# A change to a kernel

A Trainium2 kernel in Tile. Each change is traced through the code before it is run; then its result is given, and at the end why.

## The inputs

From the reference program:

~~~python
kernel_name = 'mk_macaron_d1_jaxref_r8_a7ddfe'
_drawn_inputs = setup_inputs
def setup_inputs(seed: int=0):
    np.random.seed(seed)
    _w = jnp.asarray
    def _L0_attn_setup():
        import jax, jax.numpy as jnp
        import numpy as np
        H = 32
        DN = 128
        DR = 64
        DV = 128
        DQ = DN + DR
        HID = 512
        NEG_INF = -1e+30
        key = jax.random.key(seed)
        k0, k1, k2, k3 = jax.random.split(key, 4)
        B, S = (4, 128)
        hidden_states = jax.random.normal(k0, (B, S, HID), dtype=jnp.float32)
        wq = jax.random.normal(k1, (HID, H * DQ), dtype=jnp.float32) * 0.02
        wkv = jax.random.normal(k2, (HID, H * (DN + DV) + DR), dtype=jnp.float32) * 0.02
        wo = jax.random.normal(k3, (H * DV, HID), dtype=jnp.float32) * 0.02
        return {'hidden_states': hidden_states, 'wq': wq, 'wkv': wkv, 'wo': wo}
    _L0_attn_in = _L0_attn_setup()
    def _L0_ffn_setup():
        import jax, jax.numpy as jnp
        import numpy as np
        BATCH, SEQ, D = (2, 256, 512)
        K, TOPK, RANK = (64, 16, 16)
        ALPHA = 32.0
        SCALING = ALPHA / RANK
        key = jax.random.key(seed)
        k1, k2, k3, k4 = jax.random.split(key, 4)
        x = jax.random.normal(k1, (BATCH, SEQ, D), dtype=jnp.float32)
        A = jax.random.normal(k2, (K, RANK, D), dtype=jnp.float32) * 0.02
        B = jax.random.normal(k3, (K, D, RANK), dtype=jnp.float32) * 0.02
        Wr = jax.random.normal(k4, (K, D), dtype=jnp.float32) * 0.02
        return {'x': x, 'A': A, 'B': B, 'Wr': Wr}
    _L0_ffn_in = _L0_ffn_setup()
    _d = {'L0_attn_hidden_states': _L0_attn_in['hidden_states'], 'L0_attn_wq': _L0_attn_in['wq'], 'L0_attn_wkv': _L0_attn_in['wkv'], 'L0_attn_wo': _L0_attn_in['wo'], 'L0_ffn_A': _L0_ffn_in['A'], 'L0_ffn_B': _L0_ffn_in['B'], 'L0_ffn_Wr': _L0_ffn_in['Wr']}
    _x0 = _d['L0_attn_hidden_states']
    _d['L0_attn_hidden_states'] = jax.random.normal(jax.random.fold_in(jax.random.key(seed), 1), (4, 256, 512), dtype=_x0.dtype)
    del _x0
    return _d
def setup_inputs(seed=0):
    import zlib
    import numpy as np
    out = dict(_drawn_inputs(seed))
    spreads = {}
    factors = {'L0_attn_wq': 4.189, 'L0_ffn_A': 2.73, 'L0_ffn_Wr': 2.896}
    for name, (base, spread) in spreads.items():
        noise = np.random.default_rng([zlib.crc32(name.encode()), seed]).standard_normal(out[name].shape)
        drawn = base * np.exp(spread * noise) if base else spread * noise
        out[name] = jnp.asarray(drawn.astype(out[name].dtype))
    for name, factor in factors.items():
        out[name] = (out[name] * factor).astype(out[name].dtype)
    return out
~~~

## The kernel

This version passes the check below. Parts that the changes do not touch are left out, as marked.

~~~python
from contextlib import ExitStack
import concourse.bass as bass
import concourse.tile as tile
from concourse import mybir
from concourse._compat import with_exitstack
from concourse.masks import make_identity
F32 = mybir.dt.float32
AF = mybir.ActivationFunctionType
ALU = mybir.AluOpType
AX = mybir.AxisListType
P = 128
B, S, D = 4, 256, 512
N = B * S
NT = N // P
DC = D // P
H, DN, DR, DV = 32, 128, 64, 128
DQ = DN + DR
HG = 2
NG = H // HG
E, R = 64, 16
KR = E * R
KC = KR // P
SCALE = DQ ** -0.5
EPS = 1e-5
MASKED = -1e30
TAKEN = -3e38
# ... lines 27 to 38 left out
):
    nc = tc.nc
    const = ctx.enter_context(tc.tile_pool(name="const", bufs=1))
    small = ctx.enter_context(tc.tile_pool(name="small", bufs=4))
    scratch = ctx.enter_context(
        tc.tile_pool(name="scratch", bufs=1, space=bass.MemoryType.DRAM)
    )
    turning = ctx.enter_context(
        tc.tile_pool(name="turning", bufs=3, space=bass.MemoryType.DRAM)
    )
    xscope = ctx.enter_context(ExitStack())
    xpool = xscope.enter_context(tc.tile_pool(name="xop", bufs=1))
    vpool = xscope.enter_context(tc.tile_pool(name="wv", bufs=1))
    ps_mm = ctx.enter_context(tc.tile_pool(name="ps_mm", bufs=5, space=bass.MemoryType.PSUM))
    ps_s = ctx.enter_context(tc.tile_pool(name="ps_s", bufs=1, space=bass.MemoryType.PSUM))
    ps_t = ctx.enter_context(tc.tile_pool(name="ps_t", bufs=2, space=bass.MemoryType.PSUM))
    x = const.tile([P, NT, D], F32, tag="x", name="x")
    def load_x(ts):
        for t in ts:
            nc.sync.dma_start(x[:, t, :], x_in[t * P : (t + 1) * P, :])
    load_x((0, 1))
    wr_sb = const.tile([P, DC, E], F32, tag="wr", name="wr_sb")
    nc.sync.dma_start(wr_sb, wr_t.rearrange("(c p) e -> p c e", p=P))
    ident = const.tile([P, P], F32, tag="ident", name="ident")
    make_identity(nc, ident)
    eps = const.tile([P, 1], F32, tag="eps", name="eps")
    nc.gpsimd.memset(eps, EPS)
    warm = const.tile([P, 1], F32, tag="warm", name="warm")
    nc.scalar.activation(warm, eps, AF.Sqrt)
    zeros = const.tile([P, P], F32, tag="zeros", name="zeros")
    nc.vector.memset(zeros, 0.0)
    idle = ps_s.tile([P, 512], F32, tag="s", name="idle")
    for _ in range(14):
        nc.tensor.matmul(idle[:, 0:P], lhsT=zeros, rhs=zeros, start=True, stop=True)
    def norm_stats(ts, name):
        n = len(ts)
        mv = small.tile([P, n, 2], F32, tag="mv", name=f"mv_{name}")
        for j, t in enumerate(ts):
            st = small.tile([P, nc.vector.BN_STATS_DIM], F32, tag="st", name=f"st_{name}_{t}")
            tc.keep_in_program_order(nc.vector.bn_stats(out=st, in_=x[:, t, :]))
            nc.vector.bn_aggr(out=mv[:, j, :], in_=st)
        std = small.tile([P, n], F32, tag="std", name=f"std_{name}")
        nc.scalar.activation(std, mv[:, :, 1], AF.Sqrt, bias=eps)
        minus = small.tile([P, n], F32, tag="minus", name=f"minus_{name}")
        nc.scalar.mul(minus, mv[:, :, 0], -1.0)
        rstd = small.tile([P, n], F32, tag="rstd", name=f"rstd_{name}")
        nc.vector.reciprocal(rstd, std)
        bias = small.tile([P, n], F32, tag="bias", name=f"bias_{name}")
# ... lines 87 to 89 left out
    def normed(pool, ts, name, made=None):
        made = made or [pool.tile([P, D], F32, tag="xn", name=f"xn_{name}_{t}") for t in ts]
        for t, xn, (rstd, bias) in zip(ts, made, norm_stats(ts, f"{name}_{ts[0]}")):
            nc.scalar.activation(xn, x[:, t, :], AF.Identity, bias=bias, scale=rstd)
        return made
    def turned_x(xn, name):
        pt = ps_t.tile([P, DC, P], F32, tag="pt", name=f"ptx_{name}")
        for c in range(DC):
            nc.tensor.transpose(pt[:, c, :], xn[:, c * P : (c + 1) * P], ident)
        return pt
    STEPS = (
# ... lines 101 to 108 left out
    STEPS_LATE = (
# ... lines 110 to 117 left out
    READS = (
        (0, 0, 0), (1, 1, 0), (0, 1, 0), (0, 1, 1), (1, 1, 1), (0, 0, 1), (1, 0, 0), (1, 1, 2)
    )
    LAST = (3, 4, 5, 6)
    def left_sums(eng, s, a11, a12, a21, a22, *of, pinned=False, between=None):
        s3 = s[3] if len(s) > 3 else a21
        r11, r12, r21, r22 = of or (a11, a12, a21, a22)
        for to, a, b, op in (
            (s[0], r21, r22, ALU.add),
            (s[1], s[0], r11, ALU.subtract),
            (s[2], r12, s[1], ALU.subtract),
            (s3, r11, r21, ALU.subtract),
        ):
# ... lines 131 to 135 left out
        return {"M1": a11, "M2": a12, "M3": s[2], "M4": a22, "M5": s[0], "M6": s[1], "M7": s3}
    def right_sums(eng, t, b11, b12, b21, b22, late=None, pinned=False):
        right, pieces = right_pieces(t, b11, b12, b21, b22)
        late = late or eng
        for piece, on in zip(pieces, (eng, eng, late, late)):
            made = piece(on)
            if pinned:
                tc.keep_in_program_order(made)
                pinned = False
        return right
    def right_pieces(t, b11, b12, b21, b22):
        sums = ((b12, b12, b11), (t[0], b22, b12), (t[1], t[0], b11), (t[2], b21, t[0]))
        pieces = [lambda eng, of=of: eng.tensor_tensor(*of, ALU.subtract) for of in sums]
        return (
            {"M1": b11, "M2": b21, "M3": b22, "M4": t[2], "M5": b12, "M6": t[0], "M7": t[1]},
            pieces,
        )
    def seven(product, read, name, steps=STEPS):
        banks = {}
        for m, b, first, reads in steps:
            if first:
                banks[b] = ps_mm.tile([P, 512], F32, tag="mm", name=f"{name}_{b}")
            product(m, banks[b], first)
            for r in reads:
                read(r, banks[b])
            yield
    def take(steps, n):
        for _ in range(n):
            next(steps, None)
    A_AT = {"M5": 0, "M6": 1, "M7": 2, "M4": 3}
    A_GIVEN = {"M1": (0, 0), "M2": (1, 0), "M3": (1, 1)}
    kept_a = scratch.tile([P, 4, 2, 512], F32, tag="kept_a", name="kept_a")
    kept_b = scratch.tile([P, 4, 4, 256], F32, tag="kept_b", name="kept_b")
    a_v = a_t.rearrange("(c p) k -> p c k", p=P)
    b_v = b_t.rearrange("(c p) d -> p c d", p=P)
    def a_block(k, n):
        return slice(2 * k, 2 * k + 2), slice(512 * n, 512 * n + 512)
    def b_block(k, n):
        return slice(4 * k, 4 * k + 4), slice(256 * n, 256 * n + 256)
    def load_experts(scope, name, side, eng, between):
        pool = scope.enter_context(
            tc.tile_pool(name=f"{name}_w", bufs=1, side=side, reuse_waits="tile")
        )
        b_sb = pool.tile([P, KC, D], F32, tag="b", name=f"b_{name}")
        bt = pool.tile([P, 3, 4, 256], F32, tag="bt", name=f"bt_{name}")
        a_sb = pool.tile([P, DC, KR], F32, tag="a", name=f"a_{name}")
        at = pool.tile([P, 3, 2, 512], F32, tag="at", name=f"at_{name}")
# ... lines 183 to 194 left out
        def keep():
            nc.sync.dma_start(kept_a[:, 0], a_of[1])
            nc.sync.dma_start(kept_a[:, 1:4].rearrange("p t c k -> p (t c k)"), at.rearrange("p t c k -> p (t c k)"))
            nc.sync.dma_start(kept_b[:, 0], b_of[1])
            nc.sync.dma_start(kept_b[:, 1:4].rearrange("p t c d -> p (t c d)"), bt.rearrange("p t c d -> p (t c d)"))
# ... lines 200 to 204 left out
    def load_kept(pool, of, m):
        kept, view, block, shape = (
            (kept_a, a_v, a_block, [P, 2, 512]) if of == "a" else (kept_b, b_v, b_block, [P, 4, 256])
        )
        to = pool.tile(shape, F32, tag=f"{of}_{m}", name=f"{of}_f2_{m}", bufs=1)
        if m in A_GIVEN:
            c, e = block(*A_GIVEN[m])
            nc.sync.dma_start(to, view[:, c, e])
        else:
            nc.sync.dma_start(to, kept[:, A_AT[m]])
        return to
    def ffn(name, pairs, a_sums, b_sums, after, late, aside=None):
        with ExitStack() as scope:
            work = scope.enter_context(
                tc.tile_pool(name=f"{name}_work", bufs=2, side="right", reuse_waits="tile")
            )
            def gates(n, ps):
                sc = work.tile([P, E], F32, tag="sc", name=f"sc_{n}")
                nc.vector.tensor_copy(sc, ps[:, 0:E])
                top = work.tile([P, 8], F32, tag="top", name=f"top_{n}")
                nc.vector.max(out=top, in_=sc)
                left = work.tile([P, E], F32, tag="left", name=f"left_{n}")
# ... lines 227 to 229 left out
                top2 = work.tile([P, 8], F32, tag="top2", name=f"top2_{n}")
                nc.vector.max(out=top2, in_=left)
                left2 = work.tile([P, E], F32, tag="left2", name=f"left2_{n}")
# ... lines 233 to 235 left out
                nmax = work.tile([P, 1], F32, tag="nmax", name=f"nmax_{n}")
# ... lines 237 to 239 left out
                gate = work.tile([P, E], F32, tag="gate", name=f"gate_{n}", bufs=4)
                den = work.tile([P, 1], F32, tag="den", name=f"den_{n}")
# ... lines 242 to 244 left out
                rden = work.tile([P, 1], F32, tag="rden", name=f"rden_{n}")
# ... lines 246 to 248 left out
            def prepare(pair):
# ... lines 250 to 252 left out
                xt = work.tile([P, 2, DC, P], F32, tag="fxT", name=f"fxT_{n}")
# ... lines 254 to 256 left out
                xs = work.tile([P, 4, 2, P], F32, tag="fxs", name=f"fxs_{n}")
# ... lines 258 to 269 left out
                for i, t in enumerate(pair):
                    ps = ps_mm.tile([P, 512], F32, tag="mm", name=f"pr_{name}_{t}")
# ... lines 272 to 281 left out
            def hidden(pair, left, hgs):
                n = f"{name}_{pair[0]}"
                hg = hgs[pair] = work.tile([P, 2, KR], F32, tag="hg", name=f"hg_{n}")
                def product(m, ps, first):
                    for c in range(2):
                        nc.tensor.matmul(
                            ps,
                            lhsT=left[m][:, c, :],
                            rhs=a_right[m][:, c, :],
                            start=first and c == 0,
                            stop=c == 1,
                            skip_group_check=True,
                        )
                def read(r, ps):
                    i, j, adds = READS[r]
                    to = hg[:, i, j * 512 : (j + 1) * 512]
                    if adds == 1:
                        nc.vector.tensor_tensor(to, to, ps, ALU.add)
                    elif adds:
                        nc.vector.tensor_copy(to, ps)
                    else:
                        nc.scalar.copy(to, ps)
# ... lines 304 to 307 left out
            def gated(hg, gate, pinned):
                ek = E // 2
                for j in range(2):
                    for i in range(2):
                        to = hg[:, i, j * 512 : (j + 1) * 512].rearrange("p (e r) -> p e r", r=R)
                        of = gate[i][:, j * ek : (j + 1) * ek].unsqueeze(2)
                        made = nc.gpsimd.tensor_tensor(
                            to, to, of.to_broadcast([P, ek, R]), ALU.mult
                        )
                        if pinned:
                            tc.keep_in_program_order(made)
            def turned(pair, hg):
                n = f"{name}_{pair[0]}"
                hgT = work.tile([P, 2, KC, P], F32, tag="hgT", name=f"hgT_{n}")
                hs = work.tile([P, 3, 4, P], F32, tag="hs", name=f"hs_{n}", bufs=1)
                s1, s2, s4 = (hs[:, i] for i in range(3))
                a11, a12, a21, a22 = (hgT[:, i, j : j + 4] for i in range(2) for j in (0, 4))
                for i, j in ((0, 0), (1, 0), (1, 1), (0, 1)):
                    pool, tag = (ps_t, "pt") if i or j else (ps_s, "s")
                    pt = pool.tile([P, 4, P], F32, tag=tag, name=f"pth_{n}_{i}_{j}")
# ... lines 328 to 344 left out
                def product(m, ps, first):
                    for c in range(4):
                        nc.tensor.matmul(
                            ps[:, 0:256],
                            lhsT=left[m][:, c, :],
                            rhs=b_right[m][:, c, :],
                            start=first and c == 0,
                            stop=c == 3,
                            skip_group_check=True,
                        )
                def read(r, ps):
                    i, j, _ = READS[r]
                    to = x[:, pair[i], j * 256 : (j + 1) * 256]
                    nc.vector.tensor_tensor(to, to, ps[:, 0:256], ALU.add)
# ... lines 359 to 415 left out
    OUTER = {"M1": 0, "M2": 1, "M7": 2, "M4": 3, "M5": 4, "M3": 5, "M6": 6}
    INNER = {"M1": 0, "M2": 1, "M7": 2, "M4": 3, "M5": 4, "M6": 5, "M3": 6}
    xop = [xpool.tile([P, 7, S], F32, tag=f"x{o}", name=f"xop_{o}") for o in range(7)]
    early = [xop[o][:, 6] for o in (6, 5)]
    def inner_sums(o, eng, between=None):
        blocks = [xop[o][:, i] for i in range(4)]
        if o < 2:
            blocks[2] = early[o]
        left_sums(
            eng,
            [xop[o][:, i] for i in (4, 5, 6, 2)],
            *blocks,
            pinned=o > 1,
            between=between,
        )
    def last_outer():
        for of, i in ((early[1], 2), (xop[1][:, 3], 3)):
            tc.keep_in_program_order(
                nc.gpsimd.tensor_tensor(xop[5][:, i], of, xop[6][:, i], ALU.subtract)
            )
# ... lines 436 to 466 left out
    def right_sums_of(p):
        tiles = {}
        def load():
            w = tiles["w"] = opool.tile([P, HG, 512], F32, tag="w", name=f"wo_{p}", bufs=1)
            nc.sync.dma_start(w, wo_v[:, p * HG : (p + 1) * HG, :])
        def one(i):
            w = tiles["w"]
            if i == 0:
                tiles["t"] = opool.tile([P, 3, 256], F32, tag="t", name=f"to_{p}", bufs=1)
            t = [tiles["t"][:, k] for k in range(3)]
            b11, b12, b21, b22 = (
                w[:, k, n * 256 : (n + 1) * 256] for k in range(2) for n in range(2)
            )
            to, a, b = ((b12, b12, b11), (t[0], b22, b12), (t[1], t[0], b11), (t[2], b21, t[0]))[i]
            nc.gpsimd.tensor_tensor(to, a, b, ALU.subtract)
        def keep():
            to = kept_right[p // 4][:, p % 4]
            nc.sync.dma_start(to[:, 0], tiles["w"][:, 0, 256:512])
            nc.sync.dma_start(to[:, 1:4], tiles["t"])
        return load, [lambda i=i: one(i) for i in range(4)], keep
    def two_levels(pool, bufs, name, blocks):
# ... lines 488 to 490 left out
        def made(m):
            t[m] = pool.tile([P, 7, P], F32, tag="w", name=f"{name}_{m}", bufs=bufs)
            right[m] = {n: t[m][:, i] for n, i in inner.items()}
            if m == "M1":
                right["M7"] = right["M1"]
            return t[m]
        def load(m):
            made(m)
            for i, view in enumerate(blocks(*at[m])):
                nc.sync.dma_start(t[m][:, i : i + 3 : 2], view)
        def less(to, a, b):
            return nc.gpsimd.tensor_tensor(to, a, b, ALU.subtract)
        def plain(m):
            return t[m][:, 0:4]
# ... lines 505 to 516 left out
    FIRST_SUMS = ("T", "M1", "M2", "M6o", "M6", "M5", "M3", "M4o")
    weights = {}
    def begin_qk(p):
        weights["qk", p] = two_levels(
            qkpool,
            7,
            f"wqk_{p}",
            lambda k, n: [view[:, 2 * k : 2 * k + 2, p * HG + n, 0:DN] for view in (wq_v, wk_v)],
        )
    def begin_v(k):
        weights["v", k] = two_levels(
            vpool,
            6,
            f"wv_{k}",
            lambda c, n: [wv_v[:, 2 * c : 2 * c + 2, (2 * k + n) * HG + j] for j in range(HG)],
        )
    def load_all(key):
        for m in ("M1", "M5", "M2", "M3"):
            weights[key][1](m)
    def sum_all(key, pinned=False):
        sums = weights[key][2]
        for name in FIRST_SUMS:
            for one in sums[name]:
                made = one()
                if pinned:
                    tc.keep_in_program_order(made)
                    pinned = False
    with ExitStack() as scope:
        experts = load_experts(
            scope, "f1", "right", nc.vector, lambda i: load_x(range(4, NT) if i else (2, 3))
        )
        begin_v(0)
        load_all(("v", 0))
        first_layer = ffn(
# ... lines 551 to 554 left out
            late=True,
            aside=lambda: sum_all(("v", 0), True),
        )
        take(first_layer, 3)
        experts[2]()
    def right_pool(scope, name):
        return scope.enter_context(
            tc.tile_pool(name=name, bufs=2, side="right", reuse_waits="tile")
        )
# ... lines 564 to 569 left out
    mask = pairs.tile([P, 3, P], F32, tag="mask", name="mask", bufs=1)
    nc.gpsimd.memset(mask, 0.0)
    for blk in (0, 2):
        nc.gpsimd.affine_select(
# ... lines 574 to 576 left out
            fill=MASKED,
            base=0,
            pattern=[[-1, P]],
            channel_multiplier=1,
# ... lines 581 to 583 left out
    BLOCK = ((0, 3), (1, 2))
    def chain(*parts):
        for part in parts:
            yield from part
    def make_qk(p):
        if p >= NG:
            return
        right = weights["qk", p][0]
        dst = qks[p] = pairs.tile([P, 4, 2, 512], F32, tag="qk", name=f"qk_{p}")
        def part(blocks, r):
            i, j, _ = READS[r]
            return dst[:, blocks, j, i * S : (i + 1) * S]
        def stage(ms, read, name):
            def product(n, ps, first):
                for i, m in enumerate(ms):
                    nc.tensor.matmul(
                        ps[:, i * S : (i + 1) * S],
                        lhsT=right[m][n],
                        rhs=xop[OUTER[m]][:, INNER[n]],
                        start=first and i == 0,
                        stop=True,
                        skip_group_check=True,
                    )
            def read_all(r, ps):
                read(r, ps[:, 0 : len(ms) * S].rearrange("p (m s) -> p m s", s=S))
            yield from seven(product, read_all, f"pqk_{p}_{name}")
        one, base = slice(1, 2), slice(3, 4)
        def add(to, of, ps):
            nc.vector.tensor_tensor(to, of, ps, ALU.add)
        def m1(r, ps):
            to = part(base, r)
            if READS[r][2]:
                add(to, to, ps)
            else:
                nc.scalar.copy(to, ps)
        def onto_copy(blocks):
            def read(r, ps):
                to = part(blocks, r)
                add(to, to if READS[r][2] else part(base, r).to_broadcast(to.shape), ps)
            return read
        def onto(blocks):
            def read(r, ps):
                to = part(blocks, r)
                add(to, to, ps if ps.shape == to.shape else ps.to_broadcast(to.shape))
            return read
        def m47(r, ps):
            two = part(slice(2, 3), r)
            if READS[r][2]:
                both = part(slice(1, 3), r)
                add(both, both, ps)
            else:
                nc.scalar.copy(part(one, r), ps[:, 0:1])
                add(two, part(base, r), ps[:, 1:2])
            if r in LAST:
                nc.gpsimd.tensor_tensor(part(one, r), part(one, r), two, ALU.add)
        yield from stage(("M1",), m1, "a")
        if p > 0:
# ... lines 641 to 643 left out
        else:
            yield from stage(("M2",), onto_copy(slice(0, 1)), "n")
            yield from stage(("M6",), onto(base), "o")
        yield from stage(("M4", "M7"), m47, "c")
        yield from stage(("M5",), onto(slice(2, 4)), "d")
        if p < 2:
            begin_qk(p + 1)
            load_all(("qk", p + 1))
            sum_all(("qk", p + 1), p == 0)
        yield from stage(("M3",), onto(base), "e")
    vbuf = pairs.tile([P, 6, HG, 512], F32, tag="v", name="vbuf", bufs=1)
    def v_of(p, j, t):
        k, n = divmod(p, 2)
        half, t = divmod(t, 4)
        slot = 2 + 2 * (k % 2) + half if n else half
        return vbuf[:, slot, j, t * P : (t + 1) * P]
    def v_stages(k):
# ... lines 661 to 663 left out
        u = 2 + 2 * (k % 2)
        def stage(ms, read, name, behind=None):
            def product(n, ps, first):
                for i, m in enumerate(ms):
                    for t in range(2):
                        nc.tensor.matmul(
                            ps[:, i * S + t * P : i * S + (t + 1) * P],
                            lhsT=xop[OUTER[m]][:, INNER[n], t * P : (t + 1) * P],
                            rhs=right[m][n],
                            start=first and i == 0 and t == 0,
                            stop=True,
                            skip_group_check=True,
                        )
            def read_all(r, ps):
                i, j, adds = READS[r]
                def part(slots):
                    return vbuf[:, slots, j, i * S : (i + 1) * S]
                of = ps[:, 0 : len(ms) * S].rearrange("p (m s) -> p m s", s=S)
                read(part, adds, of, r)
            yield from seven(product, read_all, f"pv_{k}_{name}")
            if behind is not None:
                behind()
        one, two, second = slice(u, u + 1), slice(u + 1, u + 2), slice(1, 2)
        def add(to, of, ps):
            nc.vector.tensor_tensor(to, of, ps, ALU.add)
        def m1(part, adds, ps, r):
            if adds:
                add(part(one), part(one), ps)
            else:
                nc.scalar.copy(part(one), ps)
        def onto_copy(slots):
            def read(part, adds, ps, r):
                to = part(slots)
                add(to, to if adds else part(one).to_broadcast(to.shape), ps)
            return read
        def onto(slots):
            def read(part, adds, ps, r):
                to = part(slots)
                add(to, to, ps if ps.shape == to.shape else ps.to_broadcast(to.shape))
            return read
        def m47(part, adds, ps, r):
            if adds:
                both = part(slice(1, u + 2, u))
                add(both, both, ps)
            else:
                nc.scalar.copy(part(second), ps[:, 0:1])
                add(part(two), part(one), ps[:, 1:2])
            if r in LAST:
                nc.gpsimd.tensor_tensor(part(second), part(second), part(two), ALU.add)
        return {
            "M1": stage(("M1",), m1, "a", weights["v", k][2]["T3"][0] if k == 1 else None),
            "M2": stage(("M2",), onto_copy(slice(0, 1)), "n"),
            "M6": stage(("M6",), onto(one), "o"),
            "M2M6": stage(("M2", "M6"), onto_copy(slice(0, u + 1, u)), "b"),
            "M4M7": stage(("M4", "M7"), m47, "c"),
            "M5": stage(("M5",), onto(slice(u, u + 2)), "d"),
            "M3": stage(("M3",), onto(one), "e"),
        }
    v_by = {}
# ... lines 723 to 736 left out
    LEFT_AT = {"M1": 0, "M7": 1, "M2": 2, "M4": 3, "M5": 4, "M6": 5, "M3": 6}
    RIGHT_AT = {"M5": 0, "M6": 1, "M7": 2, "M4": 3}
    GIVEN = {"M1": (0, 0), "M2": (1, 0), "M3": (1, 256)}
    kept_left = [
        scratch.tile([P, 4, 7, 512], F32, tag=f"left_{k}", name=f"left_{k}") for k in range(NG // 4)
    ]
    kept_right = [
        scratch.tile([P, 4, 4, 256], F32, tag=f"right_{k}", name=f"right_{k}") for k in range(NG // 4)
    ]
    def keep_first(p):
        nc.sync.dma_start(kept_left[p // 4][:, p % 4, 0], attns[p][:, 0, 0:512])
    def left_sums_of(p):
        tiles = {}
        a11, a21, a12, a22 = (attns[p][:, j, h * 512 : (h + 1) * 512] for j in range(2) for h in range(2))
        eng = nc.vector if p == NG - 1 else nc.gpsimd
        to = kept_left[p // 4][:, p % 4]
        def one(i):
            if i == 0:
                tiles["s"] = hold.tile([P, 3, 512], F32, tag="so", name=f"so_{p}", bufs=1)
            s = [tiles["s"][:, k] for k in range(3)]
            o, a, b, op = (
                (s[0], a21, a22, ALU.add),
                (s[1], s[0], a11, ALU.subtract),
                (s[2], a12, s[1], ALU.subtract),
                (a21, a11, a21, ALU.subtract),
            )[i]
            eng.tensor_tensor(o, a, b, op)
        def keep(parts):
            blocks = attns[p].rearrange("p j (h t) -> p (j h) t", h=2)
            for i in parts:
                nc.sync.dma_start(to[:, i], blocks[:, i] if i < 4 else tiles["s"][:, i - 4])
        return [lambda i=i: one(i) for i in range(4)], keep
    def keep_last(p):
        blocks = attns[p].rearrange("p j (h t) -> p (j h) t", h=2)
        nc.sync.dma_start(kept_left[p // 4][:, p % 4, 2:4], blocks[:, 2:4])
    outer = {}
    OUT_ORDER = ("M1", "M2", "M6", "M5", "M3", "M7", "M4")
    IN_ORDER = ("M1", "M2", "M6", "M5", "M7", "M3", "M4")
    stream = {}
    def out_products():
        operands, tiles = {}, {}
        L_AT = {"M1": 0, "M7": 1, "M2": 2, "M4": 3, "M5": 4, "M6": 5, "M3": 6}
        R_AT = {"M1": 0, "M5": 1, "M2": 2, "M3": 3, "M6": 4, "M7": 5, "M4": 6}
        SUMS = (
            (0, (4, 1, 3, ALU.add)),
            (1, (1, 1, 0, ALU.subtract)),
            (0, (5, 4, 0, ALU.subtract)),
# ... lines 784 to 789 left out
        def from_dram(k, g):
            m, of = OUT_ORDER[k // 4], k % 4
            of_g = slice(2 * g, 2 * g + 2)
            left = kept_left[of][:, of_g, LEFT_AT[m]]
            if m in GIVEN:
                h, d = GIVEN[m]
                h += 8 * of + 4 * g
                return left, wo_v[:, h : h + 3 : 2, d : d + 256]
            return left, kept_right[of][:, of_g, RIGHT_AT[m]]
        def load_first(g, bufs=7):
            of_l, of_r = from_dram(0, g)
            if g == 0:
                free = [
                    qkpool.tile([P, 7, P], F32, tag="w", name=f"o_first_{i}", bufs=bufs)
# ... lines 804 to 814 left out
        def sums_first(g):
            for side, (to, a, b, op) in SUMS:
                for part in tiles[0, g][2:3] if side else tiles[0, g][0:2]:
                    nc.vector.tensor_tensor(part[:, to], part[:, a], part[:, b], op)
                yield
        def load(k, groups=(0, 1)):
            m, of = OUT_ORDER[k // 4], k % 4
            if 0 in groups:
                pool, n = (outer["pool"], 1) if k > 6 and k % 4 == 3 else (stream["pool"], 3)
                tiles[k] = (
                    pool.tile([P, 2, 7, S], F32, tag="l", name=f"ol_{m}_{of}", bufs=n),
                    pool.tile([P, 2, 7, P], F32, tag="r", name=f"or_{m}_{of}", bufs=n),
# ... lines 827 to 832 left out
        def sums(k, groups=slice(0, 2)):
            for side, (to, a, b, op) in SUMS:
                of = tiles[k][side][:, groups]
                nc.vector.tensor_tensor(of[:, :, to], of[:, :, a], of[:, :, b], op)
                yield
        def operand(k, n, g, t):
            cols = slice(t * P, (t + 1) * P)
            if k == 0:
                parts = tiles[0, g]
                return parts[t][:, L_AT[n]], parts[2][:, R_AT[n]]
            left, right = tiles[k]
            return left[:, g, L_AT[n], cols], right[:, g, R_AT[n]]
        def block(i, j):
            return x[:, 4 * i : 4 * i + 4, j * 256 : (j + 1) * 256]
        def read(m, banks):
            if m == "M1":
                y = outer["pool"].tile([P, 4, 256], F32, tag="u", name="yu", bufs=1)
                outer["u"] = y
            else:
                y = outer["pool"].tile([P, 4, 256], F32, tag="y", name=f"y_{m}", bufs=1)
# ... lines 853 to 860 left out
            )
            def add(to, of, more):
                nc.vector.tensor_tensor(to, of, more, ALU.add)
            nc.scalar.copy(y22, acc["M1"])
# ... lines 865 to 888 left out
        def accumulators(k):
            pools = (ps_t, ps_mm, ps_t, ps_s) if k % 8 else 4 * (ps_mm,)
            tags = {ps_t: "pt", ps_mm: "mm", ps_s: "s"}
            return [
                pool.tile([P, 512], F32, tag=tags[pool], name=f"po_{OUT_ORDER[k // 4]}_{i}")
                for i, pool in enumerate(pools)
            ]
# ... lines 896 to 937 left out
    def probs(h, b, by_dma=True):
        n = f"{h}_{b}"
        p, j = divmod(h, HG)
        half, a = divmod(b, 2)
        qT, kT = (qks[p][:, BLOCK[half][j], i, a * S : (a + 1) * S] for i in range(2))
        ps = ps_s.tile([P, 512], F32, tag="s", name=f"ps_{n}")
        nc.tensor.matmul(ps[:, 0:P], lhsT=qT[:, 0:P], rhs=kT[:, 0:P], start=True, stop=True)
        nc.tensor.matmul(ps[:, P : 3 * P], lhsT=qT[:, P : 2 * P], rhs=kT, start=True, stop=True)
        s = work.tile([P, 3 * P], F32, tag="s", name=f"s_{n}", bufs=3)
        least = small.tile([P, 2], F32, tag="least", name=f"least_{n}")
        den = small.tile([P, 2], F32, tag="aden", name=f"aden_{n}")
        rden = small.tile([P, 2], F32, tag="arden", name=f"arden_{n}")
        parts = (slice(0, P), slice(P, 3 * P))
        for i, cols in enumerate(parts):
            nc.vector.tensor_tensor_reduce(
                out=s[:, cols],
                in0=ps[:, cols],
                in1=mask_f[:, cols],
                scale=-SCALE,
                scalar=-TAKEN,
                op0=ALU.add,
                op1=ALU.min,
                accum_out=least[:, i : i + 1],
            )
        yield
        for i, cols in enumerate(parts):
            nc.scalar.activation(
                s[:, cols],
                s[:, cols],
                AF.Exp,
                bias=least[:, i : i + 1],
                scale=-1.0,
                accum_out=den[:, i : i + 1],
            )
        yield
        nc.vector.reciprocal(rden, den)
        if not by_dma:
            for i, cols in enumerate(parts):
                nc.scalar.mul(s[:, cols], s[:, cols], rden[:, i : i + 1])
            pTs[h, b] = s
            return
        pn = ps_t.tile([P, 4, 3, 32], F32, tag="pt", name=f"pn_{n}")
        for i, cols in enumerate(parts):
            nc.scalar.mul(
                pn[:, :, i : 2 * i + 1, :].rearrange("p k t c -> p t k c"),
                s[:, cols].rearrange("p (t k c) -> p t k c", k=4, c=32),
                rden[:, i : i + 1],
            )
        yield
        nc.vector.transpose(s, pn.rearrange("p k t c -> p (k t c)"))
        moved = turning.tile([P, 4, 96], F32, tag="moved", name=f"moved_{n}")
        for q in range(4):
            nc.sync.dma_start(
                moved[:, q].rearrange("(k r) x -> r k x", r=32),
                s[32 * q : 32 * q + 32].rearrange("r (k x) -> r k x", k=4),
            )
        yield
        pT = pTs[h, b] = work.tile([P, 4, 3, 32], F32, tag="pT", name=f"pT_{n}")
        nc.sync.dma_start(pT.rearrange("p q t c -> p (q t c)"), moved.rearrange("p q x -> p (q x)"))
    pTs = {}
    def turn(h, b):
        s = pTs[h, b]
        pt = ps_t.tile([P, 3, 4, 32], F32, tag="pt", name=f"ptp_{h}_{b}")
        for i in range(3):
            nc.tensor.transpose(
                pt[:, i].rearrange("p q c -> p (q c)"), s[:, i * P : (i + 1) * P], ident
            )
        pT = pTs[h, b] = work.tile([P, 4, 3, 32], F32, tag="pT", name=f"pT_{h}_{b}")
        nc.scalar.copy(pT.rearrange("p q t c -> p t q c"), pt)
    def attend(h, b):
        n = f"{h}_{b}"
        p, j = divmod(h, HG)
        if p not in attns:
            attns[p] = hold.tile([P, HG, N], F32, tag="attn", name=f"attn_{p}")
        of = pTs.pop((h, b)).rearrange("p q t c -> p t q c")
        po = ps_t.tile([P, 512], F32, tag="pt", name=f"pa_{n}")
        nc.tensor.matmul(
            po[:, 0 : 2 * P],
            lhsT=v_of(p, j, 2 * b),
            rhs=of[:, 0:2],
            start=True,
            stop=False,
        )
        nc.tensor.matmul(
            po[:, P : 2 * P],
            lhsT=v_of(p, j, 2 * b + 1),
            rhs=of[:, 2:3],
            start=False,
            stop=True,
        )
        nc.scalar.copy(attns[p][:, j, b * S : (b + 1) * S], po[:, 0:S])
# ... lines 1029 to 1036 left out
    def first_products(n):
        for _ in range(n):
            take(first_v, 1)
            take(first_qk, 1)
# ... lines 1041 to 1054 left out
    ENGINES = {EngineType.PE, EngineType.DVE, EngineType.Activation, EngineType.Pool, EngineType.SP}
    FIRST_UNITS = (
# ... lines 1057 to 1065 left out
    Q_SUMS = {
# ... lines 1067 to 1071 left out
    Q_NEXT = {7: ("T", "M1")}
    Q_LOADS = {6: ("M1", "M5"), 7: ("M2", "M3")}
    V_LOADS = {3: ("M1", "M5", "M2"), 5: ("M3",)}
    V_SUMS = ({4: ("T",), 5: ("M1", "M2"), 6: ("M6o",), 7: ("M6",)}, {1: ("T3",), 3: ("M4o",), 5: ("M5",), 6: ("M3",)})
    LEFT_SUMS = ({3: (0, 1), 4: (2, 3)}, {4: (0, 1), 5: (2,), 6: (3,)})
    RIGHT_SUMS = ({1: (0, 1, 2, 3)}, {0: (0, 1), 1: (2, 3)})
    LEFT_STORES = (
# ... lines 1079 to 1082 left out
    def merged(p):
        q = [0.43 * m for m in (1, 2, 2, 1, 1) for _ in range(7)]
        v = [0.89] * 14 if p % 2 else [0.44] * (21 if p < NG - 2 else 14)
        at, out, total = [0, 0.0, 0, 0.0], [], (sum(q), sum(v) * (1 if p < NG - 2 else 1.4))
        while at[0] < len(q) or at[2] < len(v):
            of_v = at[2] < len(v) and (at[0] == len(q) or at[3] / total[1] < at[1] / total[0])
            k, of, i = ("v", v, 2) if of_v else ("q", q, 0)
            cost = of[at[i]]
            out.append((k, cost))
            at[i] += 1
            at[i + 1] += cost
        return out
    units = [(h, b) for h in range(H) for b in range(B)]
    def sums_of(p, unit):
        found = []
        def some(key, names):
            if key in weights:
                for name in names:
                    found.extend(weights[key][2][name])
        if p < NG - 2:
            some(("qk", p + 2), Q_NEXT.get(unit, ()))
        if p > 1:
            some(("v", p // 2 + 1), V_SUMS[p % 2].get(unit, ()))
            some(("qk", p + 1), Q_SUMS.get(unit, ()))
        elif unit == 2:
            some(("qk", 2), ("T3",))
        if p < NG - 1:
            found.extend(lefts[p - 1][0][i] for i in LEFT_SUMS[p % 2].get(unit, ()))
            found.extend(rights[p - 1][1][i] for i in RIGHT_SUMS[p % 2].get(unit, ()))
            if p == NG - 2 and unit == 5:
                found.extend(rights[NG - 2][1])
        elif unit == 4:
            found.extend(rights[NG - 1][1])
        return found
    rights = [right_sums_of(p) for p in range(NG)]
    lefts = {}
    nothing = iter(())
    pending = [nothing]
    def classic(number):
        return number < 8 or number >= 8 * NG - 10
    def written(p, unit, steps, streams, transfers):
        number = 8 * p + unit
        made = probs(*units[number], not classic(number))
        next(made)
        todo = sums_of(p, unit)
        t, done, n = 0.65, 0, len(todo)
        marks = [(2.0, made), (2.4, pending.pop(0)), (2.5, transfers), (3.4, made)]
        if not classic(number):
            marks.append((4.6, made))
        if not classic(number - 2):
            marks.append((3.3, units[number - 2]))
        if classic(number - 1):
            marks += [(1.0, ("turn", *units[number - 1])), (2.2, units[number - 1])]
        if number == 8 * NG - 9:
            marks += [(2.2 + 0.4 * i, streams_o) for i in range(8)]
        marks.sort(key=lambda mark: mark[0])
        pending.append(made)
        def mark(of):
            if of is transfers:
                transfers()
            elif not isinstance(of, tuple):
                take(of, 1)
            elif len(of) == 3:
                turn(*of[1:])
                return 0.33
            else:
                attend(*of)
                return 0.65
            return 0
        for i, (k, cost) in enumerate(steps):
            take(streams[k], 1)
            t += cost
            while done < n and (done + 0.5) / n <= (i + 1) / len(steps):
                todo[done]()
                done += 1
            while marks and marks[0][0] <= t:
                t += mark(marks.pop(0)[1])
        for _, of in marks:
            mark(of)
    def last_transfers(unit):
        load = outer["load"]
        if unit == 1:
            load(2)
        elif unit == 2:
            rights[NG - 1][0]()
        elif unit == 3:
            keep_first(NG - 1)
            load(3, (0,))
        elif unit == 4:
            lefts[NG - 2][1]((0, 2, 3))
        elif unit == 5:
            load(3, (1,))
            lefts[NG - 2][1]((1, 4))
        elif unit == 6:
            load(4)
            rights[NG - 1][2]()
        elif unit == 7:
            lefts[NG - 2][1]((5, 6))
    for p in range(NG):
        last = p == NG - 1
        streams = {"q": make_qk(p + 1), "v": make_v(p), "f": first_qk, "g": first_v}
        if p == NG - 2:
            streams_o = out_products()
        if p == 0:
            for unit in range(HG * B):
                made = probs(*units[unit], False)
                for _ in made:
                    pass
                for k in FIRST_UNITS[unit]:
                    if k in "tb":
                        if unit:
                            (turn if k == "t" else attend)(*units[unit - 1])
                    else:
                        take(streams[k], 1)
            for k in "fgqv":
                take(streams[k], 100)
            written_out.close()
            written_out.enter_context(tc.manual_schedule(engines=ENGINES))
            rights[0][0]()
            continue
        if last:
            xscope.close()
            streaming = ExitStack()
            stream["pool"] = streaming.enter_context(
                tc.tile_pool(name="stream", bufs=3, reuse_waits="tile")
            )
            streams["o"] = streams_o
            outer["load"](1)
            parts = [[("o", 0.44)] * n for n in (6, 6, 6, 5, 5, 5, 6, 6)]
        else:
            steps = merged(p)
            share = sum(cost for _, cost in steps) / 8
            parts, t = [[] for _ in range(8)], 0.0
            for step in steps:
                parts[min(7, int((t + 0.5 * step[1]) / share))].append(step)
                t += step[1]
        for unit in range(HG * B):
            if unit == 2:
                lefts[p - 1] = left_sums_of(p - 1)
            def transfers(p=p, unit=unit):
                if p < NG - 2:
                    if unit == min(Q_LOADS):
                        begin_qk(p + 2)
                    for m in Q_LOADS.get(unit, ()):
                        weights["qk", p + 2][1](m)
                k = p // 2 + 1
                if p % 2 == 0 and 2 * k < NG:
                    if unit == min(V_LOADS):
                        begin_v(k)
                        v_by[k] = v_stages(k)
                    for m in V_LOADS.get(unit, ()):
                        weights["v", k][1](m)
                for back in (1, 2):
                    if p - back >= 0 and not (p == NG - 1 and back == 1):
                        stores = LEFT_STORES[2 if p - back == NG - 3 else (p - back + 1) % 2].get(unit + 8 * (back - 1), ())
                        if stores:
                            lefts[p - back][1](stores)
                if p == NG - 1:
                    last_transfers(unit)
                    return
                if unit == (3 if p == NG - 2 else 4 - p % 2):
                    rights[p - 1][2]()
                if unit == (3 if p == NG - 2 else 5):
                    rights[p][0]()
                if p == NG - 2:
                    if unit == 6:
                        take(streams_o, 1)
                    if unit == 7:
                        rights[NG - 2][2]()
                        take(streams_o, 1)
            if p == NG - 1 and unit == 3:
                for one in lefts[p - 1][0]:
                    one()
            written(p, unit, parts[unit], streams, transfers)
        for k in "qv":
            take(streams[k], 100)
    projecting = streams_o
    take(projecting, 3)
    turn(*units[-1])
    take(projecting, 2)
    attend(*units[-1])
    take(projecting, 4)
    keep_last(NG - 1)
    lefts[NG - 1] = left_sums_of(NG - 1)
    for one in lefts[NG - 1][0]:
        one()
    written_out.close()
    done = 54
    def store(_, pair):
        yield
        for t in pair:
            for d in (slice(0, 256), slice(256, 512)):
                nc.sync.dma_start(out[t * P : (t + 1) * P, d], x[:, t, d])
    second_layer = None
    for step in range(done, 8 * 7 * 7):
        if step == 55:
            lefts[NG - 1][1]((1, 4, 5, 6))
            attention.close()
            outer["pool"] = right_pool(ctx, "outer")
        if step == 14 * 8:
            f2_weights = right_pool(ctx, "f2_w")
            a_right, b_right = {}, {}
            second_layer = ffn(
                "f2",
                [(t, t + 1) for t in range(0, NT, 2)],
                lambda: a_right,
                lambda: b_right,
                after=store,
                late=False,
            )
        if second_layer and step % 28 == 0 and len(a_right) < 7:
            m = ("M1", "M2", "M6", "M5", "M7", "M3", "M4")[len(a_right)]
            a_right[m] = load_kept(f2_weights, "a", m)
        if step in (8 * 7 * 5 + 36, 8 * 7 * 6 + 20):
            next(second_layer)
        take(projecting, 1)
    take(projecting, 1)
    streaming.close()
    late_weights = ctx.enter_context(tc.tile_pool(name="f2_wb", bufs=1, reuse_waits="tile"))
    for m in ("M1", "M2", "M6", "M5", "M7", "M3", "M4"):
        b_right[m] = load_kept(late_weights, "b", m)
    for _ in second_layer:
# ... lines 1305 to 1313 left out
):
    import numpy as np
    import concourse.bacc as bacc
    from concourse.bass_utils import run_bass_kernel_spmd
    given = {
        "x": np.asarray(L0_attn_hidden_states).reshape(N, D),
# ... lines 1320 to 1328 left out
    for name, a in given.items():
        a = np.ascontiguousarray(a)
        arrays[f"in_{name}"] = a
        args.append(
            nc.dram_tensor(f"in_{name}", a.shape, mybir.dt.from_np(a.dtype), kind="ExternalInput").ap()
        )
    args.append(nc.dram_tensor("out_x", (N, D), F32, kind="ExternalOutput").ap())
# ... lines 1336 to 1340 left out
~~~

## The check

Each version is built for the chip and then run in the instruction-level simulator with its race detector on. The run must end, and the outputs must be finite and agree with the reference within bounds. A version can fail by a data race, a semaphore race, a deadlock, NaN or inf, wrong values, a read of memory that it has not written, or a refusal by the build. The simulator fills memory that was never written with NaN and refuses most reads of bytes that still belong to an earlier tile. Tile gives a tile its slot at its first write; tiles of one tag take their slots in the order in which the code first writes them, while other ready work may be reordered; a deadlock over slots is found when the kernel is built. The race detector takes semaphore waits and drains, with what follows from them, as order. Queue order serves between TensorE's matmuls and transposes, except in the row-tile case below; on another engine it does not order a compute instruction's write after an earlier compute instruction's read, whatever the distance. It also counts as data races, when nothing orders them, two engines on one PSUM bank and 32-partition quadrant, reads included; two matmuls from different row tiles of one tiling mode into one bank and quadrant; and two Pool instructions in which different Q7 cores both read or both write the same 16 partitions, the cores being counted from each operand's start partition. A wait on an engine's compute instruction covers its earlier compute instructions. Most reads of SBUF or PSUM bytes last written under another tensor's name are refused, padding included.

## Change 1, to the kernel above

~~~diff
--- before.py
+++ after.py
@@ -1,3 +1,4 @@
+import heapq
 from contextlib import ExitStack
 import concourse.bass as bass
 import concourse.tile as tile
@@ -632,8 +633,8 @@
                 both = part(slice(1, 3), r)
                 add(both, both, ps)
             else:
+                add(two, part(base, r), ps[:, 1:2])
                 nc.scalar.copy(part(one, r), ps[:, 0:1])
-                add(two, part(base, r), ps[:, 1:2])
             if r in LAST:
                 nc.gpsimd.tensor_tensor(part(one, r), part(one, r), two, ALU.add)
         yield from stage(("M1",), m1, "a")
@@ -706,8 +707,8 @@
                 both = part(slice(1, u + 2, u))
                 add(both, both, ps)
             else:
+                add(part(two), part(one), ps[:, 1:2])
                 nc.scalar.copy(part(second), ps[:, 0:1])
-                add(part(two), part(one), ps[:, 1:2])
             if r in LAST:
                 nc.gpsimd.tensor_tensor(part(second), part(second), part(two), ALU.add)
         return {
@@ -1116,49 +1117,54 @@
         return found
     rights = [right_sums_of(p) for p in range(NG)]
     lefts = {}
-    nothing = iter(())
-    pending = [nothing]
+    clock, events = [0.0], []
+    def later(time, what, *of):
+        heapq.heappush(events, (time, len(events) + 1000 * len(order), what, of))
+        order.append(None)
+    order = []
+    def goes_on(time):
+        clock[0] += time
+        while events and events[0][0] <= clock[0]:
+            _, _, what, of = heapq.heappop(events)
+            what(*of)
+    def turn_at(h, b):
+        turn(h, b)
+        clock[0] += 0.33
+    def attend_at(h, b):
+        attend(h, b)
+        clock[0] += 0.65
     def classic(number):
         return number < 8 or number >= 8 * NG - 10
+    EXP, MUL, TURN, BACK, PRODUCT = 1.9, 3.4, 5.2, 9.0, 14.5
+    CLASSIC = 5.6, 6.8
     def written(p, unit, steps, streams, transfers):
         number = 8 * p + unit
-        made = probs(*units[number], not classic(number))
+        unit_of = units[number]
+        t = clock[0]
+        made = probs(*unit_of, not classic(number))
         next(made)
         todo = sums_of(p, unit)
-        t, done, n = 0.65, 0, len(todo)
-        marks = [(2.0, made), (2.4, pending.pop(0)), (2.5, transfers), (3.4, made)]
-        if not classic(number):
-            marks.append((4.6, made))
-        if not classic(number - 2):
-            marks.append((3.3, units[number - 2]))
-        if classic(number - 1):
-            marks += [(1.0, ("turn", *units[number - 1])), (2.2, units[number - 1])]
+        done, n = 0, len(todo)
+        later(t + EXP, take, made, 1)
+        later(t + MUL, take, made, 1)
+        later(t + 2.5, transfers)
+        if classic(number):
+            later(t + CLASSIC[0], turn_at, *unit_of)
+            later(t + CLASSIC[1], attend_at, *unit_of)
+        else:
+            later(t + TURN, take, made, 1)
+            later(t + BACK, take, made, 1)
+            later(t + PRODUCT, attend_at, *unit_of)
         if number == 8 * NG - 9:
-            marks += [(2.2 + 0.4 * i, streams_o) for i in range(8)]
-        marks.sort(key=lambda mark: mark[0])
-        pending.append(made)
-        def mark(of):
-            if of is transfers:
-                transfers()
-            elif not isinstance(of, tuple):
-                take(of, 1)
-            elif len(of) == 3:
-                turn(*of[1:])
-                return 0.33
-            else:
-                attend(*of)
-                return 0.65
-            return 0
+            for i in range(8):
+                later(t + 2.2 + 0.4 * i, take, streams_o, 1)
+        goes_on(0.65)
         for i, (k, cost) in enumerate(steps):
             take(streams[k], 1)
-            t += cost
             while done < n and (done + 0.5) / n <= (i + 1) / len(steps):
                 todo[done]()
                 done += 1
-            while marks and marks[0][0] <= t:
-                t += mark(marks.pop(0)[1])
-        for _, of in marks:
-            mark(of)
+            goes_on(cost)
     def last_transfers(unit):
         load = outer["load"]
         if unit == 1:
@@ -1199,6 +1205,8 @@
             written_out.close()
             written_out.enter_context(tc.manual_schedule(engines=ENGINES))
             rights[0][0]()
+            later(1.0, turn_at, *units[7])
+            later(2.2, attend_at, *units[7])
             continue
         if last:
             xscope.close()
@@ -1257,17 +1265,16 @@
         for k in "qv":
             take(streams[k], 100)
     projecting = streams_o
-    take(projecting, 3)
-    turn(*units[-1])
-    take(projecting, 2)
-    attend(*units[-1])
-    take(projecting, 4)
+    done = 45
+    while events:
+        take(projecting, 1)
+        goes_on(0.44)
+        done += 1
     keep_last(NG - 1)
     lefts[NG - 1] = left_sums_of(NG - 1)
     for one in lefts[NG - 1][0]:
         one()
     written_out.close()
-    done = 54
     def store(_, pair):
         yield
         for t in pair:
~~~

### Trace

1. Inventory, in the diff's order.
   - `import heapq` is added.
   - `make_qk` `m47`: the DVE `add(two, …)` now precedes the ScalarE copy. Slots 1, 2 and 3 of the `qk` tile and one `mm` bank are touched.
   - `v_stages` `m47`: the same swap, on `vbuf` slots 1, u, u+1.
   - `written`: marks and `pending` become a heap with a running clock. Tags `s`, `pt`, `moved`, `pT`, `attn` and the `vbuf` reads move in time.
   - End of `p == 0`: turn and attend of unit 7 are queued at 1.0 and 2.2.
   - Tail: the fixed takes become a drain of events, and `done` starts at 45.

2. Swap in `m47`. Does either instruction feed the other? In `make_qk`, `two` is slice(2,3), `one` is slice(1,2), `base` is slice(3,4). The add writes slot 2 from slot 3 and `ps[:, 1:2]`; the copy writes slot 1 from `ps[:, 0:1]`. In `v_stages`, `part(two)` is slot u+1, `part(one)` slot u and `part(second)` slot 1, with u = 2 or 4. All are distinct. The GpSimd sum for `r in LAST` still follows both and has only SBUF operands. Both engines read one PSUM bank, which the Trainium skill's PSUM page calls a collision if simultaneous. Tile orders any same-bank pair of two engines within one tile, in whichever order they are written. The swap changes no value.

3. Heap mechanics. Could a tie compare functions? The second key is `len(events) + 1000 * len(order)`. `order` grows by one per push while only tens of events are held, so keys are unique. `later` names `order` before its assignment, but is only called afterwards. `transfers` binds p and unit by defaults. `streams_o` exists when number 119 pushes its takes.

4. Generator steps. DMA form: `next` does the scores and reduce; EXP 1.9 the exponent; MUL 3.4 writes `pn`; TURN 5.2 transposes and stores `moved`; BACK 9.0 loads `pT`; PRODUCT 14.5 attends. That is one `next` plus four takes for four yields and a tail, complete. Classic form: two takes end it with `pTs[h, b] = s` at 3.4, before the turn at 5.6. Every `pTs.pop` has its writer earlier.

5. Unit length. Costs for q: 49 × 0.43 = 21.07. Even p below 14 adds 21 × 0.44 = 9.24, so 3.79 per unit; with 0.65 and one attend of 0.65 this is 5.09. Odd p: 33.53/8 = 4.19, giving 5.49. p = 14: 27.23/8 = 3.40, giving 4.70. p = 15: about 3.3 plus 0.98.

6. Is `vbuf` overwritten before a delayed attend reads it? Even p reads slots 0 and 1 (`slot = … if n else half`); b = 0, 1 use slot 0. `M2M6` writes slots 0 and u. `make_v` is partly left out, but 14 odd steps at 0.89 fit the two double stages `M2M6` and `M4M7`, and the 21 even ones three single stages. The last slot 0 reader in an even p is unit 5, due at s5 + 14.5. The steps of units 5 to 7 give 11.37, three starts 1.95, and attends of units 3 and 4 give 1.3: 14.62 at the end of unit 7. It either fires there, or in the next unit at `goes_on(0.65)`, which stands before the step loop. With a boundary off by 0.2 the clock is still above 15.0 there. No odd-p product is taken before it.

7. Slot 1: units 6 and 7 of an even p are due two units later, by unit 1 or 2 of the odd p. `M4M7` is the second half of 14 steps, near unit 4. Slots u' of the previous pair: their attends end by unit 2 of the even p, while `V_LOADS` brings the next v weights at unit 3 and `V_SUMS` makes M1 at unit 5. Closed by those tables.

8. SBUF tile lifetimes. `s` has three buffers and lives to 5.2 or 5.6, so two overlap. `moved` is in the DRAM pool `turning` and lives 5.2 to 9.0. `pT(n)` spans 9.0 to 14.5, `pT(n+1)` begins at 14.09, `pT(n+2)` at 19.2: two live. The old marks gave about 7.5 to 13.5 with a next at 12.6: also two. The count does not rise.

9. PSUM tag `pt`, two slots. `pn` is held 3.4 to 5.2; `turn` and `attend` write and read their tile in one call. At most one held plus one passing. Out-product accumulators use `ps_t` only from k = 4, step 56.

10. Transition at 118. Unit 117 is DMA form, due at s+14.5; classic 118 turns near s+10.3 and attends near s+11.5, so 118 overtakes 117. Keys differ, and the `attns[14]` columns are disjoint. `pT` slots: 116 attends at s+9.8, before 118's copy; 119 turns near s+15.0, after 117's attend at 14.5. Suppose jitter inverts the last pair: even if the ScalarE copy for 119 waited for the attend matmul of 117, PE has only the 119 transposes ahead of it, and these use one `pt` slot while `pa` takes the other. PE does not wait on that copy, so no cycle follows.

11. Readers of `attns`. The last attend of p−1 comes by s7+14.5, while `lefts[p-1]` is made in unit 2 and transfers run at 2.5 there, at least 16.6 after s7. Sums begin in unit 3 or 4. For p = 14 after p = 13: the attend at 14.5 against unit 2 starting near 14.9 with transfers at 17.4. For p = 15, `keep_first` in unit 3 needs attends 120 and 121, due 6.8 after their starts, about 8.4 before unit 123. The sums of p = 14 run at the start of unit 3, long after 117 and 119. `LEFT_STORES` is left out, but with back = 1 it cannot act before unit 2.

12. First write of `attns[15]`: attend 120 falls in unit 1 near 1.9 to 2.9, against 2.2 before. Other p write their first attend later than before.

13. Boundary p = 0: clock is 0, the turn at 1.0 and attend at 2.2 fall in unit 8, as the old marks did. Unit 7 reads slot 1, not slot 0. At p = 14, the eight `streams_o` takes end at 5.0, before unit 119 ends; any spill would still come before the tail. `xscope.close()` frees x operands and v weights, not `vbuf`, which is in `pairs`.

14. Tail. p = 15 takes 6+6+6+5+5+5+6+6 = 45, matching `done = 45`. Unit 127 ends near 4.3; about four takes reach 5.6, one or two more reach 6.8, so `done` is near 50 or 51, below 55. `step == 55` still closes attention, and total takes remain 392 + 1 after the prologue. `keep_last` follows an empty heap, so the last attend precedes it.

15. Weighing. No fault follows from the printed lines. The riskiest new access is the delayed attend of unit 5 against slot 0, closed by `goes_on(0.65)` before the step loop; next is the overtaking at 117 to 119, where the hidden `work` buffer count leaves some doubt. The forecast is that the version builds and agrees with the reference.

Verdict before the run: it passes the check (chance of passing: 80 in 100).

### Result

The version passed the check.

## Why change 1 passed

A near version read memory that it had not written, or went out of bounds:

~~~text
RuntimeError: Attempt to read data for sbuf tensor attn_0_1393 (id: 203) accessed memory that's potentially conflicting with
  - bt_f1_124 (line 181, id: 20)
~~~

From that version to this one:

~~~diff
--- before.py
+++ after.py
@@ -1136,5 +1136,5 @@
     def classic(number):
         return number < 8 or number >= 8 * NG - 10
-    EXP, MUL, TURN, BACK, PRODUCT = 1.9, 3.4, 4.9, 8.4, 13.0
+    EXP, MUL, TURN, BACK, PRODUCT = 1.9, 3.4, 5.2, 9.0, 14.5
     CLASSIC = 5.6, 6.8
     def written(p, unit, steps, streams, transfers):
@@ -1206,4 +1206,6 @@
             written_out.enter_context(tc.manual_schedule(engines=ENGINES))
             rights[0][0]()
+            later(1.0, turn_at, *units[7])
+            later(2.2, attend_at, *units[7])
             continue
         if last:
~~~

The fragile place is the hand-over from `p == 0` to the clocked schedule. In that first group each unit runs `(turn if k == "t" else attend)(*units[unit - 1])`, so it covers units 0 to 6 only, and unit 7 is left over. The old `written` picked it up at number 8 through `if classic(number - 1)`. The new one queues only its own unit and is first called at p = 1. `later(1.0, turn_at, *units[7])` and `later(2.2, attend_at, *units[7])` fill that gap: the clock is 0 there, so both fire inside unit 8.

The near version lacks those two lines. Unit 7 is h = 1, b = 3, so columns 768 to 1023 of `attns[0][:, 1]` were never written. The message names exactly `attn_0`, read over bytes of `bt_f1`. The reader is likely a store or the sum of `lefts[0]`: `(s[0], a21, a22, ALU.add)` takes `a22`, columns 512 to 1023 of j = 1. The message names no instruction.

The rule comes from the stated check: most reads of SBUF or PSUM bytes last written under another tensor's name are refused. The changed `TURN, BACK, PRODUCT` cannot explain it, because they time only units that `written` issues, and none of those writes `attn_0`.

On a chip. No chip run of this version is shown, and a pass in the simulator leaves that open.

The trace in hindsight. The forecast was right. Step 13 decided it: it saw that unit 7's turn and attend are queued at 1.0 and 2.2 and fall in unit 8. It did not spell out that without them a quarter of one half of `attns[0]` stays unwritten. The recounted sums hold: 5.09, 5.49 and 4.70 per unit, 14.62 for the slot 0 reader, and 45 takes. Steps 6, 8, 10 and 11 leaned partly on left-out lines (`make_v`, the `work` pool's buffers, `LEFT_STORES`). The pass settles the open doubt about overtaking at 117 to 119 for the build and simulator.

To carry over. When a schedule that finishes the previous unit is rewritten so that each unit queues its own finish, check the last unit issued by the untouched prologue: something must still write its part of the tile before the first read.
